# A change to a kernel

A Trainium2 kernel in Tile. Each change is traced through the code before it is run; then its result is given, and at the end why.

## The inputs

From the reference program:

~~~python
kernel_name = 'mk_recurrent_d2_jaxref_r8_99eb28'
~~~

The reference program's inputs, by name, type and shape:

~~~text
L0_attn_x: float32 [1, 2048, 128]
L0_attn_w_qkv: float32 [128, 384]
L0_attn_w_out: float32 [128, 128]
L0_attn_b_out: float32 [128]
L0_attn_gamma: float32 [128]
L0_attn_beta: float32 [128]
L0_ffn_attention_mask: float32 [4, 1, 512, 512]
L0_ffn_position_ids: int32 [4, 512]
L0_ffn_router_w: float32 [128, 1]
L0_ffn_router_b: float32 [1]
L0_ffn_wq: float32 [128, 128]
L0_ffn_wk: float32 [128, 128]
L0_ffn_wv: float32 [128, 128]
L0_ffn_wo: float32 [128, 128]
L0_ffn_w1: float32 [128, 512]
L0_ffn_w2: float32 [512, 128]
L0_ffn_ln1: float32 [128]
L0_ffn_ln2: float32 [128]
L1_attn_W_Q: float32 [16, 128, 64]
L1_attn_W_K: float32 [16, 128, 64]
L1_attn_W_V: float32 [16, 128, 64]
L1_attn_W_O: float32 [16, 64, 128]
L1_attn_b_Q: float32 [16, 64]
L1_attn_b_K: float32 [16, 64]
L1_attn_b_V: float32 [16, 64]
L1_attn_b_O: float32 [128]
L1_ffn_w_gate: int32 [384, 128]
L1_ffn_w_up: int32 [384, 128]
L1_ffn_w_down: int32 [128, 384]
~~~

## The kernel

This version passes the check below. Parts that the changes do not touch are left out, as marked.

~~~python
import math
from contextlib import ExitStack
from fractions import Fraction
from types import SimpleNamespace
import concourse.bass as bass
import concourse.tile as tile
from concourse import mybir
from concourse._compat import with_exitstack
from concourse.masks import make_identity
F32 = mybir.dt.float32
F32R = mybir.dt.float32r
BF16 = mybir.dt.bfloat16
I32 = mybir.dt.int32
U32 = mybir.dt.uint32
AF = mybir.ActivationFunctionType
ALU = mybir.AluOpType
AX = mybir.AxisListType
PSUM = bass.MemoryType.PSUM
DRAM = bass.MemoryType.DRAM
P = 128
S = 2048
D = 128
NC = S // P
NQ = S // 512
H = 16
HD0 = 8
G = 4
KSEL = 256
KC = KSEL - 1
SM = 512
NP = 8
NHB = 3
NS = 6
NEG = -1.0e30
MAGIC = 1.5 * 2.0**23
TWO_PI = 2 * Fraction(
    31415926535897932384626433832795028841971693993751, 10**49
)
def _parts(value, bits, n):
    out = []
    for _ in range(n):
        lsb = Fraction(2) ** (math.frexp(float(value))[1] - bits)
        part = round(value / lsb) * lsb
        out.append(float(part))
        value -= part
    return out
# ... lines 47 to 52 left out
):
    nc = tc.nc
    ctx.enter_context(nc.allow_non_contiguous_dma(reason="small weights and rows of sums"))
    const = ctx.enter_context(tc.tile_pool(name="const", bufs=1))
    small = ctx.enter_context(tc.tile_pool(name="small", bufs=4))
    ident = const.tile([P, P], F32, name="ident")
    make_identity(nc, ident)
    def row_load(name, n, pool):
        t = pool.tile([P, n], F32, name=f"row_{name}")
        nc.sync.dma_start(out=t, in_=a[name].partition_broadcast(P))
        return t
    xin = const.tile([P, NC, D], F32, name="xin")
    xn1T = const.tile([P, S], F32, name="xn1T")
# ... lines 66 to 74 left out
def transposed(nc, psum, ident, src, dst, tag, bufs, copy):
    t = psum.tile([P, 4, P], F32, tag=tag, bufs=bufs, name="t")
    for i, s in enumerate(src):
        nc.tensor.transpose(t[:, i, :], s, ident)
    n = len(src)
    copy(dst, t[:, :n, :].rearrange("p a b -> p (a b)"))
def layer0(ctx, tc, a, small, ident, xin, xn1T, row_load, second):
    nc = tc.nc
    ends, steps, block = ExitStack(), ExitStack(), ExitStack()
    ps = ends.enter_context(tc.tile_pool(name="l0_ps", bufs=1, space=PSUM))
    dram = ctx.enter_context(tc.tile_pool(name="rb_dram", bufs=2, space=DRAM))
    end = ends.enter_context(tc.tile_pool(name="l0_end", bufs=1, side="right"))
    keep = steps.enter_context(tc.tile_pool(name="l0", bufs=1))
    w_qkv = keep.tile([P, G, 4, 3, HD0], F32, name="w_qkv")
# ... lines 89 to 91 left out
    w_k = keep.tile([P, G, 4, 4, HD0], F32, name="w_k")
    w_q = keep.tile([P, G, 4, 4, HD0], F32, name="w_q")
# ... lines 94 to 96 left out
    prow = keep.tile([P, 1], I32, name="prow")
    nc.gpsimd.iota(prow, pattern=[[0, 1]], base=0, channel_multiplier=1)
    lows = []
    for n, bit in (("k", 16), ("q", 8)):
        b = small.tile([P, 1], I32, tag="low_bit")
        nc.vector.tensor_scalar(b, prow, bit, None, ALU.bitwise_and)
        f = keep.tile([P, 1], F32, name=f"low_{n}")
        nc.vector.tensor_copy(f, b)
        nc.vector.tensor_scalar(f, f, -1.0 / bit, None, ALU.mult)
        lows.append(f)
    w_v = keep.tile([P, H, HD0], F32, name="w_v")
    nc.gpsimd.tensor_copy(w_v, w_qkv[:, :, :, 2, :].rearrange("p g j d -> p (g j) d"))
    w_out = end.tile([P, D], F32, name="w_out")
# ... lines 110 to 113 left out
    router_w = keep.tile([P, 1], F32, name="router_w")
    nc.scalar.dma_start(out=router_w, in_=a["router_w"])
    router_b = row_load("router_b", 1, keep)
    rwb = keep.tile([P, P], F32, name="rwb")
    nc.gpsimd.tensor_copy(rwb, router_w.to_broadcast([P, P]))
    xne = end.tile([P, NC, 132], F32, name="xne")
    xnT = keep.tile([P, S], F32, name="xnT")
    g0 = end.tile([P, NC, D], F32, name="g0")
    rb = block.enter_context(tc.tile_pool(name="rb", bufs=1, side="right"))
    rw = block.enter_context(tc.tile_pool(name="rw", bufs=2, side="right"))
    at = steps.enter_context(tc.tile_pool(name="at", bufs=1))
    aw = steps.enter_context(tc.tile_pool(name="aw", bufs=2))
# ... lines 126 to 134 left out
class Work:
    def __init__(self, nc):
        self.nc = nc
        self.a = self.d = 0.0
    def add(self, a=0.0, d=0.0):
        self.a += a
        self.d += d
    def lesser(self, n):
        a, d = 0.07 + n / 960, 0.15 + n / 960
        if self.a + a <= self.d + d:
            self.a += a
            return True
        self.d += d
        return False
    def copy(self, dst, src, n):
        (self.nc.scalar.copy if self.lesser(n) else self.nc.vector.tensor_copy)(dst, src)
    def rsqrt(self, small, dst, v, n):
        nc = self.nc
        y = small.tile([P, n], F32, tag="rs_y", name="y")
        t = small.tile([P, n], F32, tag="rs_t", name="t")
# ... lines 155 to 164 left out
def routed_block(
    tc, a, work, rb, rw, dram, small, ps, ident, xne, xnT, g0, rwb, router_b, row_load, rest
):
    nc = tc.nc
    scale = 1.0 / math.sqrt(HD0)
    KB = (P, KC - P)
    def bank(shape):
        return ps.tile(shape, F32, tag="x", name="x")
    wqkv = rb.tile([P, 3, D], F32, name="r_wqkv")
    for t, n in enumerate(("wq", "wk", "wv")):
        nc.sync.dma_start(out=wqkv[:, t, :], in_=a[n])
    wo = rb.tile([P, D], F32, name="r_wo")
    nc.sync.dma_start(out=wo, in_=a["wo"])
    w1 = rb.tile([P, 512], F32, name="r_w1")
    nc.sync.dma_start(out=w1, in_=a["w1"])
    w2 = rb.tile([P, 4, D], F32, name="r_w2")
# ... lines 181 to 183 left out
    pos = rb.tile([P, NC], I32, name="r_pos")
    nc.sync.dma_start(out=pos, in_=a["pos"])
    tok = rb.tile([P, 512], F32, name="tok")
    nc.gpsimd.iota(
        tok, pattern=[[1, 512]], base=0, channel_multiplier=0,
        allow_small_or_imprecise_dtypes=True,
    )
    before = rb.tile([P, P], F32, name="before")
# ... lines 192 to 196 left out
    last = rb.tile([P, P], F32, name="last")
# ... lines 198 to 202 left out
    nc.gpsimd.iota(
        xne[:, :, 129], pattern=[[P, NC]], base=0, channel_multiplier=1,
        allow_small_or_imprecise_dtypes=True,
    )
    nc.gpsimd.tensor_copy(xne[:, :, 130], pos)
    qk = rb.tile([P, 2 * H, 32], F32, tag="qk_p4", name="qk")
    nc.gpsimd.memset(qk, 0.0)
    v = rb.tile([P, 2, H, 32], F32, name="r_v")
# ... lines 211 to 213 left out
    wrow = rb.tile([P, S], F32, tag="wrow_qkT", name="wrow")
    wcol = rb.tile([P, NC], F32, name="wcol")
    for i in range(NQ + 1):
        if i < NQ:
            cols = slice(512 * i, 512 * i + 512)
            t = bank([P, 512])
            nc.tensor.matmul(t, rwb, xnT[:, cols], start=True, stop=True)
            nc.scalar.activation(wrow[:, cols], t, AF.Identity, bias=router_b)
            work.add(a=0.7)
# ... lines 223 to 232 left out
    junk = rb.tile([P, S], BF16, tag="junk_mrows", name="junk")
    cnt = rb.tile([P, 3, NC], F32, name="cnt")
    nc.vector.memset(cnt, 0.0)
    for c in range(NC):
        w = wcol[:, c : c + 1]
        lo = c * P
        if c:
            nc.vector.tensor_scalar(
                junk[:, :lo], wrow[:, :lo], w, None, ALU.is_ge, ALU.add,
                accum_out=cnt[:, 0, c : c + 1],
            )
# ... lines 244 to 246 left out
        nc.vector.tensor_scalar(
            junk[:, lo:], wrow[:, lo:], w, None, ALU.is_gt, ALU.add,
            accum_out=cnt[:, 1, c : c + 1],
        )
# ... lines 251 to 253 left out
        )
        work.add(d=2.9 if c < NC // 2 else 2.7 - lo / 960)
        yield
    rank = rb.tile([P, NC], F32, name="rank")
    nc.vector.tensor_reduce(rank, cnt.rearrange("p a c -> p c a"), AX.X, ALU.add)
    xs = rb.tile([P, 2, 131], F32, name="xs")
    made = []
    for c in range(-2, NC, 2):
        hots = made
        if c + 2 < NC:
            made = [rw.tile([P, KSEL], F32, tag="og", bufs=4, name="hot") for _ in range(2)]
            for i in range(2):
                nc.vector.tensor_scalar(
                    made[i], tok[:, :KSEL], rank[:, c + 2 + i : c + 3 + i], None, ALU.is_equal
                )
            work.add(d=0.7)
# ... lines 270 to 279 left out
        if c:
            nc.vector.tensor_tensor(xs, xs, t, ALU.add)
        else:
            nc.vector.tensor_copy(xs, t)
        work.add(d=0.5)
        yield
    thr = small.tile([P, 1], F32, tag="thr")
    t = bank([P, 1])
    nc.tensor.matmul(t, last, xs[:, 1, 128:129], start=True, stop=True)
    nc.vector.tensor_copy(thr, t)
    unsel = rb.tile([P, NC], F32, name="unsel")
    nc.vector.tensor_scalar(unsel, wcol, thr, None, ALU.is_le)
    clamped = small.tile([P, 2], F32, tag="clamped")
    nc.vector.tensor_scalar(clamped, xs[:, :, 129], float(SM - 1), None, ALU.min)
    idx = rb.tile([P, 2], U32, name="idx")
    nc.vector.tensor_copy(idx, clamped)
    work.add(d=0.8)
    mcols = rb.tile([P, 2, SM], F32, tag="mcols_f1", name="mcols")
    for b in range(2):
        nc.gpsimd.indirect_dma_start(
            out=mcols[:, b, :], out_offset=None, in_=a["maskT"],
            in_offset=bass.IndirectOffsetOnAxis(ap=idx[:, b : b + 1], axis=0),
        )
    yield
    def rmsnorm(src, gain, dst):
        sq = rw.tile([P, 2, D], F32, tag="og", bufs=4, name="sq")
        ss = small.tile([P, 2], F32, tag="ss", name="ss")
# ... lines 307 to 310 left out
        v = small.tile([P, 2], F32, tag="rms_v", name="rms_v")
        rr = small.tile([P, 2], F32, tag="rms_r", name="rms_r")
# ... lines 313 to 322 left out
    def turned(src, name):
        dst = rb.tile([P, KSEL], F32, tag="turned", bufs=2, name=name)
        t = bank([P, 2, P])
        for b in range(2):
            nc.tensor.transpose(t[:, b, :], src[:, b, :], ident)
        work.copy(dst, t.rearrange("p a b -> p (a b)"), 256)
        return dst
    hn = rb.tile([P, 2, D], F32, tag="hn", name="hn")
    yield from rmsnorm(xs, ln1, hn)
    hnT = turned(hn, "hnT")
    yield
    mrows = rb.tile([P, 4, KSEL], F32, tag="junk_mrows", name="mrows")
# ... lines 335 to 340 left out
    mdram = dram.tile([SM, KSEL], F32, tag="mdram", bufs=1, name="mdram")
    nc.sync.dma_start(out=mdram.rearrange("(i p) k -> p i k", p=P), in_=mrows)
    msel = rb.tile([P, 2, KSEL], F32, name="msel")
    for b in range(2):
        nc.gpsimd.indirect_dma_start(
            out=msel[:, b, :], out_offset=None, in_=mdram[:, :],
            in_offset=bass.IndirectOffsetOnAxis(ap=idx[:, b : b + 1], axis=0),
        )
    inv = rb.tile([P, 4], F32, name="inv")
    for i in range(4):
        nc.gpsimd.memset(inv[:, i : i + 1], 10000.0 ** (-i / 4.0))
    ang = rb.tile([P, 2, 4], F32, name="ang")
# ... lines 353 to 359 left out
    C = _parts(big, 7, 6)
    T = _parts(TWO_PI, 12, 3)
    def turns(dst, src, period):
        nc.vector.tensor_scalar(dst, src, 1.0 / float(period), MAGIC, ALU.mult, ALU.add)
        nc.vector.tensor_scalar(dst, dst, MAGIC, None, ALU.subtract)
    def take(dst, k, part):
        nc.vector.scalar_tensor_tensor(dst, k, -part, dst, ALU.mult, ALU.add)
    k1 = rb.tile([P, 8], F32, name="k1")
    k2 = rb.tile([P, 2, 8], F32, name="k2")
    two = rb.tile([P, 2, 8], F32, name="two")
# ... lines 370 to 372 left out
    for part in C[:3]:
        take(r, k1, part)
    nc.vector.tensor_scalar(two[:, 1, :], k1, -C[3], None, ALU.mult)
    work.add(d=1.4)
    yield
# ... lines 378 to 395 left out
    sincos = rb.tile([P, 2, 2, 4], F32, name="sincos")
    nc.scalar.activation(sincos.rearrange("p t b i -> p t (b i)"), two, AF.Sin)
    work.add(a=1.5)
    qkT = rb.tile([P, 2, G, KSEL], F32, tag="wrow_qkT", name="qkT")
    qkvs = []
    for b in range(2):
        t = bank([P, 3 * D])
        nc.tensor.matmul(
            t, hnT[:, b * P : (b + 1) * P], wqkv.rearrange("p t m -> p (t m)"),
            start=True, stop=True,
        )
        qkv = rw.tile([P, 3 * D], F32, tag="qkv", name="qkv")
# ... lines 408 to 413 left out
    for b in range(2):
# ... lines 415 to 420 left out
        ):
            u = rw.tile([P, 2 * H, 4], F32, tag="rope", bufs=2, name="u")
# ... lines 423 to 436 left out
    oT = rb.tile([P, KSEL], F32, name="oT")
    sums = rb.tile([P, 32], F32, name="r_sums")
    p4 = rb.tile([P, 4, 2, KSEL], F32, tag="qk_p4", name="p4")
    nc.gpsimd.memset(p4[:, :, :, KC:], 0.0)
    for g in range(G):
        for j0 in (0, 2):
            js = (j0, j0 + 1)
            ts = [ps.tile([P, 2, KSEL], F32, tag="s", bufs=NS, name="t") for _ in js]
            for b in range(2):
                for t, j in zip(ts, js):
                    rows = slice(32 * j, 32 * j + HD0)
                    nc.tensor.matmul(
                        t[:, b, :], qkT[rows, 0, g, b * P : (b + 1) * P], qkT[rows, 1, g, :],
                        start=True, stop=True,
                    )
            sc = p4[:, j0 : j0 + 2, :, :KC]
# ... lines 453 to 458 left out
            top = small.tile([P, 2, 2], F32, tag="top", name="top")
            nc.vector.tensor_reduce(top, sc, AX.X, ALU.max, negate=True)
            work.add(d=1.25)
            yield
# ... lines 463 to 470 left out
        for j in range(4):
# ... lines 472 to 477 left out
            x = rw.tile([P, 2, KSEL], F32, tag="prT", bufs=4, name="prT")
# ... lines 479 to 482 left out
        for kb in range(2):
            m = KB[kb]
            for j in range(4):
                nc.tensor.matmul(
                    t[32 * j : 32 * j + 32, :], v[:m, kb, 4 * g + j, :], prT[j][:m, kb, :],
                    start=(kb == 0), stop=(kb == 1), skip_group_check=True,
                )
        og = rw.tile([P, KSEL], F32, tag="og", bufs=4, name="og")
# ... lines 491 to 500 left out
    inverse = dram.tile([H, KSEL], F32, tag="r_inverse", bufs=1, name="r_inverse")
    nc.sync.dma_start(out=inverse.rearrange("h (a q) -> (h a) q", q=32), in_=sums)
    wide = rb.tile([P, KSEL], F32, name="r_wide")
# ... lines 504 to 511 left out
    for b in range(2):
        nc.tensor.matmul(t[:, b, :], oT[:, b * P : (b + 1) * P], wo, start=True, stop=True)
    y = rb.tile([P, 2, D], F32, name="r_y")
    nc.vector.tensor_tensor(y, t, xs[:, :, 0:D], ALU.add)
    work.add(d=0.4)
    yield
    hn2 = rb.tile([P, 2, D], F32, tag="hn", name="hn2")
    yield from rmsnorm(y, ln2, hn2)
    hn2T = turned(hn2, "hn2T")
    yield
    f1 = rb.tile([P, 4, KSEL], F32, tag="mcols_f1", name="f1")
    for i in range(2):
        t = bank([P, 2, KSEL])
        for f in range(2):
            fb = 2 * i + f
            nc.tensor.matmul(
                t[:, f, :], w1[:, fb * P : (fb + 1) * P], hn2T, start=True, stop=True
            )
        nc.scalar.activation(f1[:, 2 * i : 2 * i + 2, :], t, AF.Gelu_apprx_tanh)
# ... lines 531 to 540 left out
    proc = rb.tile([P, 2, D], F32, name="proc")
    for b in range(2):
        nc.gpsimd.tensor_scalar(proc[:, b, :], y[:, b, :], xs[:, b, 128:129], None, ALU.mult)
    work.add(d=0.4)
    yield
    b_out, gamma, beta, xin = rest
    at = small.tile([P, 2, NQ], F32, tag="at")
    for i in range(NQ):
        nc.gpsimd.tensor_scalar(at[:, :, i], xs[:, :, 129], 512.0 * i, None, ALU.subtract)
    for i in range(NQ + 1):
        if i:
            put = place
        if i < NQ:
            place = [rw.tile([P, 512], F32, tag="prT", bufs=4, name=f"place{b}") for b in range(2)]
            for b in range(2):
                nc.vector.tensor_scalar(place[b], tok, at[:, b, i : i + 1], None, ALU.is_equal)
            work.add(d=1.0)
            yield
        if not i:
            continue
        cs = slice(4 * i - 4, 4 * i)
# ... lines 562 to 582 left out
        u = rw.tile([P, 4, D], F32, tag="qkv", name="gb")
# ... lines 584 to 594 left out
):
# ... lines 596 to 599 left out
    kT = at.tile([P, G, S], F32R, name="kT")
    va = at.tile([P, NC, H, HD0 + 1], F32, name="va")
    nc.gpsimd.memset(va[:, :, :, HD0 : HD0 + 1], 1.0)
    next(routed)
    def bank(shape, tag="x"):
        return ps.tile(shape, F32, tag=tag, bufs=NS if tag == "s" else 1, name="t")
    def project(dst, w, i, low, tag="x"):
        t = bank([P, 512], tag)
        nc.tensor.matmul(
            t, w.rearrange("p a b d -> p (a b d)"), xnT[:, 512 * i : 512 * i + 512],
            start=True, stop=True,
        )
        high = aw.tile([P, 512], F32R, tag="high", name="high")
        nc.scalar.copy(high, t)
        nc.vector.scalar_tensor_tensor(dst, high, low, t, ALU.mult, ALU.add)
        work.add(a=0.6, d=0.75)
    def keys(g, i, tag="x"):
        project(kT[:, g, 512 * i : 512 * i + 512], w_k[:, g, :, :, :], i, low_k, tag)
    qTs = {}
    def queries(qc, g, tag="x"):
        qTs[qc, g] = aw.tile([P, 512], F32R, tag="qT", bufs=3, name=f"qT_{qc}_{g}")
        project(qTs[qc, g], w_q[:, g, :, :, :], qc, low_q, tag)
    def values(i):
        t = bank([P, 4, P], "s")
        for n in range(4):
            c = 4 * i + n
            nc.tensor.matmul(
                t[:, n, :], xnT[:, c * P : (c + 1) * P], w_v.rearrange("p h d -> p (h d)"),
                start=True, stop=True,
            )
        nc.scalar.copy(
            va[:, 4 * i : 4 * i + 4, :, 0:HD0], t.rearrange("p c (h d) -> p c h d", d=HD0)
        )
    def normalised(i):
        cs = range(4 * i, 4 * i + 4)
        st = small.tile([P, 4, 6], F32, tag="ln_st", name="ln_st")
        mv = small.tile([P, 4, 2], F32, tag="ln_mv", name="ln_mv")
        v = small.tile([P, 4], F32, tag="ln_v", name="ln_v")
        r = small.tile([P, 4], F32, tag="ln_r", name="ln_r")
        y = small.tile([P, 4], F32, tag="rs_y", name="y")
        t = small.tile([P, 4], F32, tag="rs_t", name="t")
        for k, c in enumerate(cs):
            nc.vector.bn_stats(st[:, k, :], xin[:, c, :])
            nc.vector.bn_aggr(mv[:, k, :], st[:, k, :])
        nc.vector.tensor_scalar(v, mv[:, :, 1], 1e-5, None, ALU.add)
        nc.scalar.activation(y, v, AF.Sqrt)
        yield
# ... lines 647 to 679 left out
    def scores(n):
        qc, g, kb = n // 64, n // 16 % 4, n % 16
        r = []
        for j in range(4):
            rows = slice(32 * j, 32 * j + 32)
            t = bank([P, 512], "s")
            nc.tensor.matmul(
                t, kT[rows, g, kb * P : (kb + 1) * P], qTs[qc, g][rows, :],
                start=True, stop=True,
            )
            rt = aw.tile([P, 512], F32, tag="relu", bufs=12, name="rt")
            r.append((rt, t))
        for rt, t in r:
            if work.lesser(512):
                nc.scalar.activation(rt, t, AF.Relu, scale=scale)
            else:
                nc.vector.tensor_scalar(rt, t, scale, 0.0, ALU.mult, ALU.max)
        return [rt for rt, _ in r]
    def products(n, r):
        g, kb = n // 16 % 4, n % 16
        for j in range(4):
            nc.tensor.matmul(
                acc[32 * j : 32 * j + HD0 + 1, :], va[:, kb, 4 * g + j, :], r[j],
                start=(kb == 0), stop=(kb == NC - 1),
            )
    got = {}
    def group_out(qc, g):
        if g == 0:
            got[qc] = [
                end.tile([P, 512], F32, tag="on", bufs=3, name=f"on_{qc}"),
                small.tile([P, 64], F32, tag="sums", name=f"sums_{qc}"),
            ]
        on, sums = got[qc]
        part = end.tile([P, 512], F32, tag="part", bufs=2, name="part")
# ... lines 714 to 719 left out
    def gated(qc):
        cs = slice(4 * qc, 4 * qc + 4)
        on, sums = got[qc]
        nc.vector.tensor_scalar(sums, sums, 1e-6, None, ALU.add)
        nc.vector.reciprocal(sums, sums)
        work.add(d=0.6)
        inverse = dram.tile([H, 512], F32, tag="inverse", name="inverse")
        nc.sync.dma_start(out=inverse.rearrange("h (a q) -> (h a) q", q=64), in_=sums)
        wide = end.tile([P, 512], F32, tag="wide", bufs=1, name="wide")
# ... lines 729 to 736 left out
        for c4 in range(4):
            nc.tensor.matmul(
                t[:, c4, :], on[:, c4 * P : (c4 + 1) * P], w_out, start=True, stop=True
            )
        y = end.tile([P, 4, D], F32, tag="y", bufs=1, name="y")
# ... lines 742 to 769 left out
    def moments(src):
        n = len(src)
        st = small.tile([P, n, 6], F32, tag="ln_st", name="ln_st")
        mv = small.tile([P, n, 2], F32, tag="ln_mv", name="ln_mv")
# ... lines 774 to 779 left out
        v = small.tile([P, n], F32, tag="ln_v", name="ln_v")
        r = small.tile([P, n], F32, tag="ln_r", name="ln_r")
        nc.gpsimd.tensor_scalar(v, mv[:, :, 1], 1e-5, None, ALU.add)
        yield
        yield from work.rsqrt(small, r, v, n)
# ... lines 785 to 795 left out
    def others():
        yield from routed
        block.close()
        yield from second.ffn_weights(
            ends.enter_context(tc.tile_pool(name="l1_f", bufs=1, side="right")), work
        )
        for qc in range(NQ):
            while qc not in ready:
                yield
            yield from gated(qc)
    ends, steps, block = pools
    ready, held, other = set(), [], others()
    begin()
    for n in range(n_steps + 2):
# ... lines 810 to 816 left out
        if n in due:
            f, *args = due[n]
            f(*args)
        else:
            next(other)
        if n >= 2 and (n - 2) % 64 == 6 and n > 64:
            ready.add((n - 2) // 64 - 1)
    steps.close()
# ... lines 825 to 827 left out
    for _ in range(3):
        next(early)
    for _ in other:
        next(early, None)
    for _ in early:
        pass
# ... lines 834 to 836 left out
def layer1(ctx, tc, a, small, ident, x1, xn1T, row_load, out):
    nc = tc.nc
    HID = NHB * P
    l1 = SimpleNamespace()
    W, ffn_w = {}, {}
    K, V, Q, M, Z, ZS, WIDE = {}, {}, {}, {}, {}, {}, {}
    def ffn_weights(pool, work):
        l1.f = pool
        for n, shape in (("w_gate", [P, HID]), ("w_up", [P, HID]), ("w_down", [P, NHB, D])):
            wi = pool.tile(shape, I32, tag="wi", bufs=3, name="wi")
            src = a[n] if n != "w_down" else a[n].rearrange("(b p) m -> p b m", p=P)
            nc.sync.dma_start(out=wi, in_=src)
            ffn_w[n] = wi, pool.tile(shape, F32, name=f"f_{n}")
        for _ in range(6):
            yield
        for wi, w in ffn_w.values():
            nc.vector.tensor_scalar(w, wi, 1.0 / 127.0, None, ALU.mult)
            work.add(d=0.8)
            yield
    def opened():
        lw = ctx.enter_context(tc.tile_pool(name="l1", bufs=1))
        for n in ("W_K", "W_Q", "W_V"):
            W[n] = lw.tile([P, NP * P], F32, name=f"w_{n}")
            nc.sync.dma_start(out=W[n], in_=a[n])
        l1.b_q = lw.tile([P, NP], F32, name="b_q")
        nc.sync.dma_start(out=l1.b_q, in_=a["b_Q"])
        l1.b_k = lw.tile([P, NP], F32, name="b_k")
        nc.sync.dma_start(out=l1.b_k, in_=a["b_K"])
        l1.b_v = row_load("b_V", NP * P, lw)
        l1.W_O = lw.tile([P, NP, D], F32, name="w_W_O")
        nc.sync.dma_start(out=l1.W_O, in_=a["W_O"].rearrange("n p m -> p n m"))
        l1.b_o = row_load("b_O", D, lw)
        nc.gpsimd.tensor_scalar(W["W_Q"], W["W_Q"], 0.125, None, ALU.mult)
        nc.gpsimd.tensor_scalar(l1.b_q, l1.b_q, 0.125, None, ALU.mult)
        l1.g1 = lw.tile([P, NC, D], F32, name="g1")
        l1.acc = lw.tile([P, NC, D], F32, name="acc")
        l1.mask_q = lw.tile([P, P], F32, name="mask_q")
# ... lines 874 to 878 left out
        l1.wk = ctx.enter_context(tc.tile_pool(name="l1_w", bufs=2))
    def early(bank):
        l1.bank = bank
        for i in range(NQ - 1):
            yield from ffn(i)
        for f, i in ((keys, 0), (queries, 0), (keys, 1), (queries, 1), (values, 0), (values, 1)):
            f(0, i)()
            yield
    def ffn(i):
        cols = slice(512 * i, 512 * i + 512)
        hT = l1.f.tile([P, NHB, 512], F32, tag="hT", bufs=2, name="hT")
        for hb in range(NHB):
            hs = slice(hb * P, (hb + 1) * P)
            gate, up = l1.bank(), l1.bank()
            nc.tensor.matmul(gate, ffn_w["w_gate"][1][:, hs], xn1T[:, cols], start=True, stop=True)
            nc.tensor.matmul(up, ffn_w["w_up"][1][:, hs], xn1T[:, cols], start=True, stop=True)
            nc.scalar.activation(hT[:, hb, :], gate, AF.Silu)
            nc.vector.tensor_tensor(hT[:, hb, :], hT[:, hb, :], up, ALU.mult)
# ... lines 897 to 906 left out
    def half(e):
        return slice(64 * e, 64 * e + 64)
    def keys(pr, i):
        ws = slice(pr * P, (pr + 1) * P)
        h, lo = i // 2, 512 * (i % 2)
        if lo == 0:
            for e in range(2):
                K[pr, h, e] = l1.wk.tile([P, 1024], F32R, tag="k", bufs=6, name=f"k_{pr}_{h}_{e}")
        t = l1.bank()
        nc.tensor.matmul(
            t, W["W_K"][:, ws], xn1T[:, 512 * i : 512 * i + 512], start=True, stop=True
        )
        parts = []
# ... lines 920 to 923 left out
    def split(parts):
        for low, t, b, high in parts:
            nc.scalar.activation(high, t, AF.Identity, bias=b)
        def later():
            for low, t, b, high in parts:
                nc.vector.scalar_tensor_tensor(low, t, b, high, ALU.add, ALU.subtract)
        return later
    def values(pr, i):
        ws = slice(pr * P, (pr + 1) * P)
        h, lo = i // 2, 4 * (i % 2)
        if lo == 0:
            V[pr, h] = l1.wk.tile([P, 8, P], F32, tag="v", bufs=3, name=f"v_{pr}_{h}")
        t = l1.bank().rearrange("p (a b) -> p a b", b=P)
        for c4 in range(4):
            c = 4 * i + c4
            nc.tensor.matmul(
                t[:, c4, :], xn1T[:, c * P : (c + 1) * P], W["W_V"][:, ws], start=True, stop=True
            )
        def later():
            nc.vector.tensor_tensor(
                V[pr, h][:, lo : lo + 4, :], t,
                l1.b_v[:, ws].unsqueeze(1).to_broadcast([P, 4, P]), ALU.add,
            )
        return later
    def queries(pr, qc):
        ws = slice(pr * P, (pr + 1) * P)
        t = l1.bank()
        nc.tensor.matmul(
            t, W["W_Q"][:, ws], xn1T[:, 512 * qc : 512 * qc + 512], start=True, stop=True
        )
        parts = []
        for e in range(2):
            q = Q[pr, qc, e] = l1.wk.tile([P, 2, 512], F32R, tag="q", bufs=6, name=f"q_{pr}_{qc}_{e}")
            parts.append((q[half(e), 1, :], t[half(e), :], l1.b_q[half(e), pr : pr + 1], q[half(e), 0, :]))
        low = split(parts)
        def later():
            low()
            for e in range(2):
                q = Q[pr, qc, e]
                nc.sync.dma_start(
                    out=q[half(1 - e), :, :].bitcast(F32), in_=q[half(e), :, :].bitcast(F32)
                )
        return later
    def blocks_of(c, h):
        return min(8, c + 1 - 8 * h)
    def scores(rows):
        t = l1.ps.tile([P, 2, 512], F32, tag="s", name="t")
        flat = t.rearrange("p a b -> p (a b)")
        where, at = [], [0, 0]
        for pr, c, h, e in rows:
            qc, c4 = c // 4, c % 4
            if (pr, qc) not in M:
                M[pr, qc] = l1.wk.tile([P, 2, 4, 2], F32, tag="tops", bufs=6, name="tops")
                Z[pr, qc] = l1.wk.tile([P, 2, 4, 2], F32, tag="sums", bufs=6, name="sums")
            n = blocks_of(c, h) * P
            lo = 0 if len(rows) == 1 else 512 * e + at[e]
            at[e] += n
            where.append((lo, n))
# ... lines 982 to 986 left out
                        flat[:, lo + x : lo + y], q[:, part, c4 * P : (c4 + 1) * P], k[:, x:y],
                        start=(part == 0), stop=(part == 1),
                    )
        def maxima():
            for (pr, c, h, e), (lo, n) in zip(rows, where):
                if len(rows) == 1:
                    es, x, mask = slice(e, e + 1), flat[:, :n], l1.mask_q
                    last = x[:, n - P :]
                elif e == 0:
                    es, x = slice(0, 2), t[:, :, lo : lo + n]
                    last = x[:, :, n - P :]
                    mask = l1.mask_q.unsqueeze(1).to_broadcast([P, 2, P])
                else:
                    continue
                if h == c // 8:
                    nc.vector.tensor_tensor(last, last, mask, ALU.add)
                nc.vector.tensor_reduce(
                    M[pr, c // 4][:, h, c % 4, es], x, AX.X, ALU.max, negate=True
                )
        return maxima, (flat, where)
    def exponentials(rows, flat, where):
        p = l1.wr.tile([P, 1024], F32, tag="p", bufs=4, name="p")
        for row, (lo, n) in zip(rows, where):
            pr, c, h, e = row
            nc.scalar.activation(
                p[:, lo : lo + n], flat[:, lo : lo + n], AF.Exp,
                bias=M[pr, c // 4][:, h, c % 4, e : e + 1],
                accum_out=Z[pr, c // 4][:, h, c % 4, e : e + 1],
            )
            ex[row] = [p[:, x : x + P] for x in range(lo, lo + n, P)]
    def weigh(pr, c0, h, slot, pts):
        n0 = min(8, c0 + 1 - 8 * h)
        n1 = min(8, c0 + 2 - 8 * h)
        def step(kb):
            lo = 0 if kb < n0 else 1
            for e in range(2):
                nc.tensor.matmul(
                    l1.z[half(e), slot, lo:2, :], V[pr, h][:, kb, half(e)], pts[e][:, kb, lo:2, :],
                    start=(kb == 0), stop=(kb >= n0 - 1), skip_group_check=(kb >= n0),
                )
        return [(step, (kb,)) for kb in range(n1)]
    def halves(qc):
        return 1 + qc // 2
    def ratios(pr, qc):
        m = M[pr, qc].rearrange("p h c e -> p h (c e)")
        least = small.tile([P, 1, 8], F32, tag="least", name="least")
        nc.vector.tensor_tensor(least, m[:, 0:1, :], m[:, 1:2, :], ALU.min)
        nc.vector.tensor_tensor(m, least.to_broadcast([P, 2, 8]), m, ALU.subtract)
        nc.scalar.activation(m, m, AF.Exp)
    def shares(pr, qc):
        n = halves(qc)
        m = M[pr, qc].rearrange("p h c e -> p h (c e)")
        s = Z[pr, qc].rearrange("p h c e -> p h (c e)")
        if n == 2:
            nc.vector.tensor_tensor(s, s, m, ALU.mult)
            nc.vector.tensor_tensor(s[:, 0, :], s[:, 0, :], s[:, 1, :], ALU.add)
        nc.vector.reciprocal(s[:, 0, :], s[:, 0, :])
        if n == 2:
            nc.vector.tensor_tensor(m, s[:, 0:1, :].to_broadcast([P, 2, 8]), m, ALU.mult)
            s = m
        for h in range(n):
            w = WIDE[pr, qc, h] = l1.wr.tile([P, 8, 64], F32, tag="wide", name="wide")
            nc.gpsimd.tensor_copy(w, s[:, h, :].unsqueeze(2).to_broadcast([P, 8, 64]))
    def divided(pr, qc, h):
        t = l1.bank().rearrange("p (a b) -> p a b", b=P)
        w = WIDE[pr, qc, h].rearrange("p (c e) d -> p c (e d)", e=2)
        for c4 in range(4):
            nc.tensor.transpose(t[:, c4, :], w[:, c4, :], ident)
        def later():
            nc.vector.tensor_tensor(ZS[pr, qc, h], ZS[pr, qc, h], t, ALU.mult)
            if h:
                nc.vector.tensor_tensor(ZS[pr, qc, 0], ZS[pr, qc, 0], ZS[pr, qc, 1], ALU.add)
        return later
    def output(pr, qc):
        t = l1.bank().rearrange("p (a b) -> p a b", b=P)
        for c4 in range(4):
            nc.tensor.matmul(
                t[:, c4, :], ZS[pr, qc, 0][:, c4, :], l1.W_O[:, pr, :], start=True, stop=True
            )
        def later():
            cs = slice(4 * qc, 4 * qc + 4)
            base = l1.b_o.unsqueeze(1).to_broadcast([P, 4, D]) if pr == 0 else l1.acc[:, cs, :]
            nc.vector.tensor_tensor(l1.acc[:, cs, :], t, base, ALU.add)
            if pr == NP - 1:
                res = l1.wr.tile([P, 4, D], F32, tag="res", bufs=1, name="res")
                nc.vector.tensor_tensor(res, l1.acc[:, cs, :], l1.g1[:, cs, :], ALU.mult)
                nc.vector.tensor_tensor(res, res, x1[:, cs, :], ALU.add)
                nc.sync.dma_start(out=out.rearrange("(c p) d -> p c d", p=P)[:, cs, :], in_=res)
        return later
    def four(c0, h):
        if c0 == 8 * h:
            return [[(c0 + ci, h, e) for e in range(2) for ci in range(2)]]
        if c0 == 8 * h + 2:
            return [[(c0 + ci, h, e) for e in range(2)] for ci in range(2)]
        return [[(c0 + ci, h, e)] for e in range(2) for ci in range(2)]
    order = []
    for c0, h in (
        (4, 0), (0, 0), (6, 0), (2, 0), (8, 0), (8, 1), (10, 0), (10, 1), (12, 0), (14, 0),
        (12, 1), (14, 1),
    ):
        order += four(c0, h)
    per = len(order) // 2
    turns = [
        [[(pr, *row) for row in slot] for slot in order[i : i + 2]]
        for pr in range(NP) for i in range(0, 2 * per, 2)
    ]
    ahead = []
    for pr in range(NP):
        for turn, f, i in (
            (-7, queries, 1), (-6, keys, 0), (-5, keys, 1), (-3, queries, 0), (-2, values, 0),
            (-1, values, 1), (1, queries, 2), (3, keys, 2), (5, values, 2), (7, queries, 3),
            (9, keys, 3), (11, values, 3),
        ):
            ahead.append((pr * per + turn, f, (pr, i)))
    ahead.sort(key=lambda x: x[0])
    ahead = ahead[6:]
    left, last = {}, {}
    for r, slots in enumerate(turns):
        for pr, c, h, e in sum(slots, []):
            for key in ((pr, c // 2, h), (pr, c // 4)):
                left[key] = left.get(key, 0) + 1
                last[key] = r
    ends = sorted({r for key, r in last.items() if len(key) == 3})
    pts, ex, todo, done, after, later = {}, {}, [], [], [], []
    n_slots, due, r, waited = 0, 0, 0, 0
    def blocks(pr, c, h, e):
        key = (pr, c // 2, h)
        nb = blocks_of(c, h)
        few = blocks_of(c // 2 * 2 + 1, h) <= 4
        if (*key, e) not in pts:
            pts[(*key, e)] = l1.wr.tile(
                [P, 4 if few else 8, 2, P], F32, tag="pt4" if few else "pt8", bufs=4, name="pt"
            )
        x = ex.pop((pr, c, h, e))
        return [(pts[(*key, e)], c % 2, x, lo, min(4, nb - lo)) for lo in range(0, nb, 4)]
    def packed(rows):
        banks, room = [], 0
        for row in rows:
            for x in blocks(*row):
                if x[4] > room:
                    banks.append([])
                    room = 4
                banks[-1].append(x)
                room -= x[4]
        return banks
    def turned(banks, i0):
        out = []
        for i, items in enumerate(banks):
            t = l1.ps.tile([P, 4, P], F32, tag="t", name="t")
            copy = (nc.scalar.copy, nc.vector.tensor_copy)[(i + i0) % 2]
            k = 0
            for pt, ci, x, lo, n in items:
                for b in range(n):
                    nc.tensor.transpose(t[:, k + b, :], x[lo + b], ident)
                out.append((copy, pt[:, lo : lo + n, ci, :], t[:, k : k + n, :]))
                k += n
        return out
    def evicted(items):
        for copy, dst, t in items:
            copy(dst, t)
    def kept(pr, c0, h, slot):
        qc = c0 // 4
        if (pr, qc, h) not in ZS:
            ZS[pr, qc, h] = l1.wr.tile([P, 4, P], F32, tag="zs", bufs=5, name="zs")
        nc.scalar.copy(ZS[pr, qc, h][:, c0 % 4 : c0 % 4 + 2, :], l1.z[:, slot, :, :])
        left[pr, qc] -= 4
        if not left[pr, qc]:
            if halves(qc) == 2:
                after.append((ratios, (pr, qc)))
            after.append((shares, (pr, qc)))
            for i in range(halves(qc)):
                after.append((divided, (pr, qc, i)))
            after.append((output, (pr, qc)))
    def attention():
        nonlocal todo, later, n_slots, due, r, waited
        l1.ps = ctx.enter_context(tc.tile_pool(name="l1_ps", bufs=2, space=PSUM))
        l1.wr = ctx.enter_context(tc.tile_pool(name="l1_r", bufs=2, side="right"))
        l1.bank = lambda: l1.ps.tile([P, 512], F32, tag="m", bufs=1, name="m")
        l1.z = l1.ps.tile([P, 2, 2, P], F32, tag="z", bufs=1, name="z")
        while r < len(turns) + 1 or todo or done or after or later:
            slots = turns[r] if r < len(turns) else []
            old = sum(turns[r - 1], []) if 1 <= r < len(turns) + 1 else []
            while done:
                kept(*done.pop(0))
            new = []
            for rows in slots:
                maxima, what = scores(rows)
                maxima()
                new.append((rows, *what))
            for f in later:
                f()
            later = []
            banks = packed(old)
            cut = min(2, (len(banks) + 1) // 2)
            evicted(turned(banks[:cut], 0))
            for x in new:
                exponentials(*x)
            if after and after[0][0] in (ratios, shares):
                g, args = after.pop(0)
                g(*args)
                waited = r + 1
            some = bool(todo)
            if todo:
                share = -(-len(todo) // max(1, due + 1 - r))
                for f, args in todo[:share]:
                    f(*args)
                todo = todo[share:]
            many = sum(x[0] <= r for x in ahead) + sum(x[0] in (divided, output) for x in after)
            f = other(r) if many > 1 or not some else None
            evicted(turned(banks[cut:], cut))
            if f:
                f()
            for pr, c, h, e in old:
                key = (pr, c // 2, h)
                left[key] -= 1
                if not left[key]:
                    due = min((x + 1 for x in ends if x > r), default=r + 2)
                    slot = n_slots % 2
                    n_slots += 1
                    todo += weigh(pr, c // 2 * 2, h, slot, (pts[(*key, 0)], pts[(*key, 1)]))
                    todo.append((lambda *x: done.append(x), (pr, c // 2 * 2, h, slot)))
            f = other(r)
            later = [f] if f else []
            r += 1
    def other(r):
        if ahead and ahead[0][0] <= r:
            _, f, args = ahead.pop(0)
        elif after and after[0][0] in (divided, output) and waited < r:
            f, args = after.pop(0)
        else:
            return None
        return f(*args)
    for f in (ffn_weights, opened, early, ffn, attention):
        setattr(l1, f.__name__, f)
    return l1
def kernel(**inputs):
    import numpy as np
    import concourse.bacc as bacc
    from concourse.bass_utils import run_bass_kernel_spmd
    v = {n: np.asarray(x) for n, x in inputs.items()}
    at_most = np.minimum(np.arange(S), SM - 1)
    given = {
        "x": v["L0_attn_x"][0],
        "w_qkv": v["L0_attn_w_qkv"],
        "w_out": v["L0_attn_w_out"],
        "b_out": v["L0_attn_b_out"],
        "gamma": v["L0_attn_gamma"],
        "beta": v["L0_attn_beta"],
        "maskT": v["L0_ffn_attention_mask"][0, 0].T,
        "pos": v["L0_ffn_position_ids"][0][at_most].reshape(NC, P).T,
        "router_w": v["L0_ffn_router_w"],
        "router_b": v["L0_ffn_router_b"],
        "wq": v["L0_ffn_wq"],
        "wk": v["L0_ffn_wk"],
        "wv": v["L0_ffn_wv"],
        "wo": v["L0_ffn_wo"],
        "w1": v["L0_ffn_w1"],
        "w2": v["L0_ffn_w2"],
        "ln1": v["L0_ffn_ln1"],
        "ln2": v["L0_ffn_ln2"],
        "W_Q": v["L1_attn_W_Q"].transpose(1, 0, 2).reshape(D, -1),
        "W_K": v["L1_attn_W_K"].transpose(1, 0, 2).reshape(D, -1),
        "W_V": v["L1_attn_W_V"].transpose(1, 0, 2).reshape(D, -1),
        "W_O": v["L1_attn_W_O"].reshape(NP, P, D),
        "b_Q": v["L1_attn_b_Q"].reshape(NP, P).T,
        "b_K": v["L1_attn_b_K"].reshape(NP, P).T,
        "b_V": v["L1_attn_b_V"].reshape(-1),
        "b_O": v["L1_attn_b_O"],
        "w_gate": v["L1_ffn_w_gate"].T,
        "w_up": v["L1_ffn_w_up"].T,
        "w_down": v["L1_ffn_w_down"].T,
    }
    nc = bacc.Bacc("TRN2", target_bir_lowering=False, num_devices=1)
    arrays, aps = {}, {}
    for name, x in given.items():
        x = np.ascontiguousarray(x)
        arrays[f"in_{name}"] = x
        aps[name] = nc.dram_tensor(
            f"in_{name}", x.shape, mybir.dt.from_np(x.dtype), kind="ExternalInput"
        ).ap()
    out = nc.dram_tensor("out_0", (S, D), F32, kind="ExternalOutput").ap()
    with tile.TileContext(nc) as tc:
        mixed_layers_kernel(tc, aps, out)
    r = run_bass_kernel_spmd(nc, [arrays], core_ids=[0])
    return r.results[0]["out_0"].reshape(1, S, D)
~~~

## The check

Each version is built for the chip and then run in the instruction-level simulator with its race detector on. The run must end, and the outputs must be finite and agree with the reference within bounds. A version can fail by a data race, a semaphore race, a deadlock, NaN or inf, wrong values, a read of memory that it has not written, or a refusal by the build. The simulator fills memory that was never written with NaN and refuses most reads of bytes that still belong to an earlier tile. Tile gives a tile its slot at its first write; tiles of one tag take their slots in the order in which the code first writes them, while other ready work may be reordered; a deadlock over slots is found when the kernel is built.

## Change 1, to the kernel above

~~~diff
--- before.py
+++ after.py
@@ -1185,17 +1185,16 @@
                 g, args = after.pop(0)
                 g(*args)
                 waited = r + 1
-            some = bool(todo)
             if todo:
                 share = -(-len(todo) // max(1, due + 1 - r))
                 for f, args in todo[:share]:
                     f(*args)
                 todo = todo[share:]
-            many = sum(x[0] <= r for x in ahead) + sum(x[0] in (divided, output) for x in after)
-            f = other(r) if many > 1 or not some else None
-            evicted(turned(banks[cut:], cut))
+            f = other(r, True)
+            rest = turned(banks[cut:], cut)
             if f:
                 f()
+            evicted(rest)
             for pr, c, h, e in old:
                 key = (pr, c // 2, h)
                 left[key] -= 1
@@ -1205,14 +1204,16 @@
                     n_slots += 1
                     todo += weigh(pr, c // 2 * 2, h, slot, (pts[(*key, 0)], pts[(*key, 1)]))
                     todo.append((lambda *x: done.append(x), (pr, c // 2 * 2, h, slot)))
-            f = other(r)
+            f = other(r, False)
             later = [f] if f else []
             r += 1
-    def other(r):
-        if ahead and ahead[0][0] <= r:
+    def other(r, small):
+        nonlocal waited
+        if ahead and ahead[0][0] <= r and not small:
             _, f, args = ahead.pop(0)
         elif after and after[0][0] in (divided, output) and waited < r:
             f, args = after.pop(0)
+            waited = r
         else:
             return None
         return f(*args)
~~~

### Trace

**Step 1, the hunks.**
- Hunk 1, main loop: drops `some` and `many`. The middle call becomes `other(r, True)`. The transposes `turned(banks[cut:], cut)` (PSUM tag "t", 2 slots) are kept in `rest`, `f()` comes next, and `evicted(rest)` last.
- Hunk 2, end of turn: `other(r, False)`, whose closure goes to `later`.
- Hunk 2, `other`: gains a parameter `small` and `nonlocal waited`. The middle call cannot take from `ahead`, and taking an `after` item sets `waited = r`. This touches bank "m" (1 slot), tags "zs" (5), "wide" (2), "tops"/"sums" (6), and K, Q, V through timing.

**Step 2, names.** Does the parameter `small` hide the pool that `ratios` uses? `ratios` is a closure of `layer1` and sees the pool; only the body of `other` sees the boolean. `waited` is bound in `layer1` (`n_slots, due, r, waited = 0, 0, 0, 0`), so both `nonlocal` statements reach one variable. `rest` is a local of `attention`. Closed.

**Step 3, does a delayed `ahead` item arrive late?** The slots in `order` are 4,1,4,2,4,1,4,2,4,4,4,4 = 38, so `per = 19`. Due turns modulo 19 are 12,13,14,16,17,18,1,3,5,7,9,11, all distinct. One take at each turn's end therefore keeps up, and each item is taken in its due turn. Its `later` runs in the next turn after the scores.
- First trips: queries 2 is taken at turn 1 and its later part runs at turn 2. Its first scores, (8,0), start at slot 11, turn 5. keys 2: turn 3, later part 4; (8,1) is slot 15, turn 7. values 2: written at 6, weighed after 8.
- Middle: queries 3 is written by turn 8 and used at slot 22, turn 11. keys 3: by 10, used at slot 30, turn 15. values 3: by 12, weighed after 17.
- Next head: queries 1 at -7, keys 0 at -6, keys 1 at -5, all before turn 0. queries 0 at -3 is written at -2. values 1 is written in turn 0 after the scores; the first weigh is turn 3.

No read precedes its writer in program order.

**Step 4, the single "m" bank.** Can two closures be pending on it? The middle call writes `t = l1.bank()` and its `f()` runs before the end call. The end call's closure runs next turn in `for f in later`, before the middle call. One tile at a time.

**Step 5, `f()` before `evicted(rest)`.** Does `turned` need slots that only later evictions free? The tail has at most two banks: two slots of eight blocks give four banks. Fragmented cases, such as (0,0) with (6,0), also give four: [1,2,1],[2],[4],[3]. `cut` is 2 there. `f()` reads "m" and writes ZS or `acc`; it reads nothing in `rest`. The two kinds are in different banks. The Trainium skill's PSUM page wants engines kept apart by bank and quadrant, and the dependency tracking supplies the waits for every tile. Closed.

**Step 6, order inside `after`.** `output` needs `divided`'s closure. A middle `divided` closes in the same turn. A `divided` taken at the end closes in the next turn before the middle call. `waited = r` also prevents both in one turn. `shares` sets `waited = r + 1`; no later line lowers it below what the next test needs.

**Step 7, rate of `after`.** One item per turn now. For qc 1: shares at t, divided t+2, output t+3, next group t+4: four turns. qc 0 is the same. qc 2 and qc 3: ratios t, shares t+1, divided t+3 and t+4, output t+5: six turns. The sum is 20 against `per = 19`, so the backlog grows by one turn per pair. With p the pair number, relative to its start: shares1 8+p, output1 11+p, output0 15+p, `divided(2,1)` 20+p, output2 21+p, `divided(3,1)` 26+p, output3 27+p. Does a pool overflow?

**Step 8, "zs", five slots.** First writes in `kept`: (1,0) and (0,0) at relative 6, (2,0) and (2,1) at 11, (3,0) at 16, (3,1) at 20. For p=0 the peak stays within five. For p=4, at next-pair turn 11 (turn 30), `divided(3,1)` comes in the middle of turn 30, after `kept`: (3,0), (3,1), (1,0)', (0,0)', (2,0)', (2,1)' make six. For p=5 there is another at turn 25: (2,0), (2,1), (3,0), (3,1), (1,0)', (0,0)'. So from pair 5 on, the scalar copy into the sixth tile must wait for a release that program order places later.

**Step 9, is that a cycle?** The releasing work is the vector multiply and add in `divided(...)`'s closure. It needs WIDE, written by `shares` before that `kept` (turns 23+p-6 and 23+p for qc 2 and qc 3), the PE transposes of WIDE, and bank "m".
- The "m" tiles before it include values 2 (V slot: V[p,0] is released after (14,0) is weighed, about turn 17). values 2 does not need the blocked copy.
- The blocked copy does hold up `l1.z` weigh matmuls, and through "pt8" and "p" possibly later evictions and exponentials. `divided` reads none of these.

There is no loop of dependencies. Tile may place other ready work ahead of the blocked copy, and the tag's own first-write order is kept. It costs time, with some exposure to the scheduler.

**Step 10, correction to step 9's turn.** shares for qc 2 is at relative 18+p minus one, i.e. 17+p: 23 for p=6, 22 for p=5, before the blocked `kept` at 25. For qc 3 it is 23+p, at most 29, before 30. The conclusion stands.

**Step 11, other slots.** "wide": shares are separated by both `divided` calls in the queue; two suffice. "tops"/"sums": for p=6, shares2 is at 23 and shares3 at 29. New M at 19, 21, 24 and 30 give at most four live. K: h=0 of the new pair at turn 13 makes six, h=1 comes after the old h=0 ends at 14. Q: Q0' at 16 follows Q2's end at 10. `res` has one slot and a DMA reader, with tracked release.

**Step 12, the tail.** After `len(turns)`, `r` still rises, so `waited < r` becomes true and `after` drains, last `output` included. `acc` is updated in pair order. In layer 1, `keys`, `scores`, `opened` and `ffn` are partly left out; the diff does not touch them.

**Step 13, weighing.** Values and writers are unchanged. The riskiest access is `nc.scalar.copy(ZS[...])` for a sixth live "zs" tile in later pairs. It is closed by `divided`'s `ZS[pr, qc, 0] += ZS[pr, qc, 1]` step, which does not depend on that copy. The forecast is a pass, with a slot deadlock at build as the main alternative.

Verdict before the run: it passes the check (chance of passing: 73 in 100).

### Result

The version deadlocked.

~~~text
DeadlockException: Deadlock detected!
Tile zs_13410 (needed by I-13411, InstTensorCopy from kernel.py::1151) is waiting for a slot of tag 'zs' (without tag= or offset=, a tile's tag is its name) of pool 'l1_r' (bufs=5); all of that tag's slots are held by zs_12564, zs_12795, zs_13036, zs_13099, zs_13408.
If the tiles on a line above must be live at the same time, raise bufs= for their tag or give some of them another tag.
  line 1269, in kernel: with tile.TileContext(nc) as tc:
~~~

## Trying a fix

Tag `zs` has five slots, all held when the scalar copy in `kept` (I-13411) first writes zs_13410. The two numbers zs_13408 and zs_13410 fit the only two tiles first written in one turn, (2,0)' and (2,1)' at relative turn 11; the other four then are (3,0), (3,1), (1,0)', (0,0)'. Step 8 counts these six for pair 4, and step 9 wrongly dismisses them. The added `waited = r` in `other` allows one item a turn. With `waited = r + 1` after `shares`, the groups cost 4+4+6+6 = 20 turns against `per = 19`, so `divided(3,1)` slips to 26+p, turn 30 for pair 4, after that turn's `kept`. For no backlog to carry over, the queue must fit in 19 turns. Letting `divided` follow `shares` by one turn does it without undoing a line or adding a slot.

~~~diff
--- before.py
+++ after.py
@@ -1185,5 +1185,5 @@
                 g, args = after.pop(0)
                 g(*args)
-                waited = r + 1
+                waited = r
             if todo:
                 share = -(-len(todo) // max(1, due + 1 - r))
~~~

The groups now cost 3+3+5+5 = 16 turns, so no backlog carries over. `divided(3,1)` comes at turn 25 and the last `output` at 26, before the next pair's `shares` at 27. At most four `zs` tiles are live, at turn 25. Each `wide` pair is read before the next `shares`, and bank `m` keeps one pending closure. No space is added. The remaining risk is another slot cycle that the build had not reached. Chance of passing: 88 in 100.

The patched version passed the check.

The run shows that with the shorter wait the kernel builds and passes with `bufs=5`; that the backlog is gone rests on the count above. It was not run on a chip. The patch cures the fault for the check. It gives up the spare turn between `shares` and the first `divided`; after `ratios` there was none, since `shares` does not test `waited`. One item per turn stays. Raising `bufs` of "zs" to six or more is another possible fix, untested, and takes SBUF. The match of tiles to the message's holders is likely, since it rests on the spacing of their numbers.

## Why change 1 failed

The deciding rule is the message's: a first write needs a free slot of its tag, and all five of 'zs' were held. A slot frees only after the `divided` work and, for a tile with h = 0, the `output` work too. The message does not print the edges that keep the releasing work from running first.

Before the change, `other` did not set `waited`, so the middle call and the end call could both serve `after` in one turn.

On a chip. The build stops while the instructions are being ordered, so no program exists and nothing reaches a chip.

The trace in hindsight. Step 9 went wrong. Step 8 had placed the release after the blocked copy; step 9 then wrote "There is no loop of dependencies" and "It costs time". It assumed that the builder would pull the later `divided` ahead of the waiting write, and named "some exposure to the scheduler". Data independence alone does not establish that.

The printed order was warning enough: `while done: kept(...)` opens the turn and `f = other(r, True)` comes much later. A demand of six on "zs" before the release in program order should have led the forecast. Step 13 repeated the same closure.

A smaller slip: step 8 puts the first writes of (1,0) and (0,0) both at relative turn 6. Running `share` by hand gives 5 and 6. The sum of 20 in step 7 holds.

To carry over. When a change throttles the work that frees a tag's slots, compare service turns with turns per round and count live tiles at each first write in program order. If the count exceeds `bufs` before the releasing work is written, do not dismiss it as delay because that work looks independent.
